# A change to a kernel

A Trainium2 kernel in raw Bass. Each change is traced through the code before it is run; then its result is given, and at the end why.

## The inputs

From the reference program:

~~~python
kernel_name = 'mk_conv_attn_hybrid_d2_conv_nchw512_r4_e61d72'
~~~

The reference program's inputs, by name, type and shape:

~~~text
x: float32 [32, 128, 32, 32]
L0_conv_norm_w: float32 [128]
L0_conv_norm_b: float32 [128]
L0_conv_qkv_w: float32 [384, 128]
L0_conv_qkv_b: float32 [384]
L0_conv_proj_w: float32 [128, 128]
L0_conv_proj_b: float32 [128]
L1_attn_wq_s: float32 [128, 128]
L1_attn_wk_s: float32 [128, 128]
L1_attn_wv_r: float32 [128, 32]
L1_attn_wq_r: float32 [128, 128]
L1_attn_wk_ret: float32 [16, 16]
L1_attn_w_out: float32 [128, 128]
L1_ffn_qidx: int32 [128, 128]
L1_ffn_scales: float32 [1024]
L1_ffn_W: float32 [128, 128]
~~~

## The kernel

This version passes the check below. Parts that the changes do not touch are left out, as marked.

~~~python
from contextlib import ExitStack
import numpy as np
import concourse.bass as bass
from concourse import mybir
F32 = mybir.dt.float32
F32R = mybir.dt.float32r
I32 = mybir.dt.int32
ALU = mybir.AluOpType
ACT = mybir.ActivationFunctionType
AXIS = mybir.AxisListType
P = 128
HALF = 512
HEADS = 8
HEAD_DIM = 16
RETRIEVERS = 2
PAIRS = HEADS // 2
GROUP = 4
QUAD = 32
GROUPS_L0 = 8
EPS = 1e-5
EXP_ARG_MAX = 80.0
NF4 = [-1.0, -0.6961928009986877, -0.5250730514526367, -0.39491748809814453, -0.28444138169288635,
       -0.18477343022823334, -0.09105003625154495, 0.0, 0.07958029955625534, 0.16093020141124725,
       0.24611230194568634, 0.33791524171829224, 0.44070982933044434, 0.5626170039176941,
       0.7229568362236023, 1.0]
NF4_BLOCK = 16
VECTOR_LINKS = 36
BANKS = 6
VECTOR_LOAD = {"turn_den": 0.4, "gate_arg": 2.2, "retrieve": 1.6, "out1": 3.5, "ffn": 2, "ln2_stats": 1.5,
               "ln1_stats": 1.5, "ln1_apply": 0.3, "ln2_apply": 0.3, "q0": 2.2, "k0": 2.2, "q1": 2, "k1": 2,
               "x_tokens": 2, "value0": 1.2, "max0": 2, "norm_stats": 2}
LAST_STEP_LOAD = 5
TENSOR_LOAD = {"den": 1.8, "turn_den": 0.9, "turn_u": 0.5, "rqk": 1.7, "mixed_channels": 0.9, "out1": 1.7, "ln2_channels": 0.9,
               "ffn": 1.7, "result": 0.9, "score0": 0.9, "value0": 1.75, "ln1_channels": 0.9, "q1": 1.7, "k1": 1.7,
               "rv": 1.7, "q0": 1.7, "k0": 1.7, "v0": 1.7, "max0": 0.45, "x_tokens": 0.9, "max_rows0": 0.9,
               "max_rows1": 0.45, "values": 0.95}
VALUES_AT = 0.3
SCORES_AT = 0.08
SCORES_SPREAD = 0.18
AHEAD = {"TAIL": -1, "HEAD": 0, "FRONT": 1, "NEXT": 2}
def banks_of(stage):
    return {
        "norm_group_mean": 1, "norm_group_var": 1, "q0": 2, "k0": 2, "v0": 2, "max0": 2, "max_rows0": 2,
        "score0": 1, "x_tokens": 2, "value0": 1, "ln1_channels": 2, "q1": 2, "k1": 2, "rv": 2,
        "scores": 1, "max1": 1, "max_rows1": 1, "rqk": 2, "den": 1, "mixed_channels": 2, "out1": 2,
        "ln2_channels": 2, "ffn": 2, "result": 2,
    }.get(stage, 0)
def schedule():
    steps = [[] for _ in range(32)]
    def put(step, image, stage, arg=0):
        steps[step].append((image, stage, arg))
    for phase in range(4):
        start = 8 * ((phase + 1) % 4)
        image = "HEAD" if phase < 3 else "TAIL"
        put(start + 1, image, "evict_u", phase)
        put(start + 1, image, "den", phase)
        turn = start + (2 if phase == 3 else 3)
        put(turn, image, "turn_den", phase)
        put(turn, image, "turn_u", phase)
        put(turn, image, "gate_arg", phase)
        put(turn + 1, image, "gate", phase)
        put(turn + 1, image, "retrieve", phase)
    put(1, "HEAD", "take_values")
    put(3, "HEAD", "rqk")
    put(4, "TAIL", "mixed_channels")
    put(5, "TAIL", "out1")
    put(5, "TAIL", "ln2_stats")
    for n in range(4):
        put(7 + n // 2, "TAIL", "ln2_apply", n)
        put(18, "FRONT", "ln1_apply", n)
    put(9, "TAIL", "ln2_channels")
    put(10, "TAIL", "ffn")
    put(12, "TAIL", "result")
    for n, step in enumerate((29, 30, 30, 31, 31, 0, 0, 1, 8, 9, 10, 11, 11, 12, 12, 13)):
        put(step, "NEXT" if step > 16 else "FRONT", "score0", n)
    for n, step in enumerate((2, 4, 6, 7, 13, 14, 15, 16)):
        put(step, "FRONT", "value0", n)
    put(16, "FRONT", "ln1_stats")
    put(19, "FRONT", "ln1_channels")
    put(20, "FRONT", "q1")
    put(21, "FRONT", "k1")
    put(23, "FRONT", "rv")
    put(15, "NEXT", "norm_stats")
    put(18, "NEXT", "norm_group_mean")
    put(19, "NEXT", "norm_group_var")
    put(20, "NEXT", "norm_apply")
    put(21, "NEXT", "q0")
    put(22, "NEXT", "k0")
    put(24, "NEXT", "v0")
    for n, step in enumerate((23, 23, 23, 24, 24, 25, 26, 26)):
        put(step, "NEXT", "max0", n)
    put(26, "NEXT", "x_tokens")
    put(28, "NEXT", "max_rows0")
    in_turn = []
    for phase in range(4):
        eight = range(8 * phase, 8 * phase + 8)
        ahead = (phase + 1) % 4
        image = "HEAD" if ahead else "FRONT"
        load = [sum(VECTOR_LOAD.get(stage, 0) for _, stage, _ in steps[step]) for step in eight]
        load[7] += LAST_STEP_LOAD
# ... lines 101 to 105 left out
        for n, step in enumerate(eight):
            maxima = [(image, "max1", (ahead, use)) for use in range(first, first + count[n])]
            first += count[n]
            early = [other for other in steps[step] if other[1] in ("gate", "evict_u", "take_values")]
            placed = [(0.0, one) for one in early]
            total = sum(TENSOR_LOAD.get(stage, 0) for _, stage, _ in steps[step]) or 1
            at = 0.0
            for one in steps[step]:
                if one[1] == "max_rows0":
                    placed.append((0.95, one))
                elif one[1] == "ln1_apply":
                    placed.append((0.1 + 0.22 * one[2], one))
                elif one[1] == "ln2_apply":
                    placed.append(((0.5, 0.65, 0.15, 0.35)[one[2]], one))
                elif one not in early:
                    placed.append((at / total, one))
                    at += TENSOR_LOAD.get(one[1], 0)
            behind = ("HEAD", "values", step - 1) if step else ("TAIL", "values", 31)
            placed.append((VALUES_AT if n else 0.02, behind))
# ... lines 125 to 132 left out
    def __init__(self):
        self.taken = 0
        self.looped = 0
    def take(self):
        bank, before = self.taken % BANKS, self.taken // BANKS + self.looped
        self.taken += 1
        return bank, before
    def skip(self, stage):
        self.taken += banks_of(stage)
class Links:
    def __init__(self, sem):
        self.sem = sem
        self.count = 0
        self.looped = 0
    def next(self):
        self.count += 1
        return self.count + self.looped
def wait(engine, sem, value):
    if not isinstance(value, int) or value > 0:
        engine.wait_ge(sem, value)
def in_order(engine, steps, images, stages, banks=None, links=None, first=None):
    def image_of(b, kinds):
        if first:
            first(b)
        for step in steps:
            for kind, stage, arg in step:
                if kind in kinds:
                    if stage in stages:
                        stages[stage](b + AHEAD[kind], arg)
                    elif banks:
                        banks.skip(stage)
    image_of(-2, ("NEXT",))
    image_of(-1, ("FRONT", "NEXT"))
    image_of(0, ("HEAD", "FRONT", "NEXT"))
    banks_per_image = sum(banks_of(stage) for step in steps for _, stage, _ in step)
    assert banks_per_image % BANKS == 0
    before = links.count if links else 0
    with engine.Fori(1, images - 2) as b:
        if banks:
            banks.looped = (b - 1) * (banks_per_image // BANKS)
        if links:
            links.looped = (b - 1) * VECTOR_LINKS
        image_of(b, tuple(AHEAD))
    if links:
        assert links.count - before == VECTOR_LINKS, links.count - before
        links.looped = (images - 4) * VECTOR_LINKS
    if banks:
        banks.looped = (images - 4) * (banks_per_image // BANKS)
    image_of(images - 2, ("HEAD", "TAIL", "FRONT"))
    image_of(images - 1, ("HEAD", "TAIL"))
    image_of(images, ("TAIL",))
def build(nc, x, norm_w, norm_b, qkv_w, qkv_b, proj_w, proj_b, wq_s, wk_s, wv_r, wq_r, wk_ret, w_out,
          qidx, scales, ffn_w, y):
    images, _, height, width = x.shape
    tokens = height * width
    tiles = tokens // P
    halves = tokens // HALF
    tiles_per_half = HALF // P
    scale0 = float(P) ** -0.5
    scale1 = float(HEAD_DIM) ** -0.5
    ring = 4
    phases = (HEADS // GROUP) * halves
    steps_per_image = phases * tiles
    adds = tiles - 2
    uses_per_phase = GROUP * tiles_per_half * halves
    stack_incs = 16 * 3 * 3 * (PAIRS // 2)
    x_dram = x.rearrange("b c h w -> b c (h w)")
    y_dram = y.rearrange("b c h w -> b c (h w)")
    with ExitStack() as ctx:
        def sb(name, shape, dtype=F32):
            return ctx.enter_context(nc.sbuf_tensor(name, shape, dtype))
        def psum(name, shape):
            return ctx.enter_context(nc.psum_tensor(name, shape, F32))
        def sem(name):
            return ctx.enter_context(nc.semaphore(name))
        ps_u = psum("ps_u", [P, HALF])
        ps_tok = psum("ps_tok", [P, HALF])
        ps_bank = psum("ps_bank", [P, BANKS, HALF])
        ident = sb("ident", [P, P])
        group_mean = sb("group_mean", [P, P])
        ones = sb("ones", [P, P])
        first_row = sb("first_row", [P, P], F32R)
        p0 = sb("p0", [P, tiles, HALF])
        setup_tiles = p0[:, :, :].rearrange("p a (b n) -> p (a b) n", n=P)
        qkv_rows = setup_tiles[:, 0:3, :]
        proj_rows, ffn_rows, wq_r_sb, wk_ret_blocks = (setup_tiles[:, n, :] for n in range(3, 7))
        bias_v, proj_bias, q_value, lora, lora_part = (setup_tiles[:, n, :] for n in range(7, 12))
        q_index = setup_tiles[:, 12, :].bitcast(I32)
# ... lines 221 to 228 left out
        wv_r_sb = sb("wv_r_sb", [P, RETRIEVERS * HEAD_DIM])
        wv_sb = sb("wv_sb", [P, 4, QUAD])
        w_out_sb = sb("w_out_sb", [P, P])
        norm_cols = sb("norm_cols", [P, 2])
# ... lines 233 to 262 left out
        rqk = sb("rqk", [P, tiles, P])
        p1 = sb("p1", [P, ring, GROUP, HALF])
        p_sum = sb("p_sum", [P, GROUP, HALF])
# ... lines 266 to 292 left out
        with nc.Block() as block:
            @block.sync
            def _(sp):
# ... lines 296 to 305 left out
                for to, source in loads:
                    sp.dma_start(to, source).then_inc(weights_loaded, 16)
                with nc.allow_non_contiguous_dma(reason="384 biases, once"):
                    sp.dma_start(qkv_bias[:, :], qkv_b.rearrange("(t o) -> o t", o=P)).then_inc(weights_loaded, 16)
# ... lines 310 to 316 left out
                def link(instruction):
                    instruction.then_inc(links.sem, 1)
                    pool.wait_ge(links.sem, links.next())
# ... lines 320 to 369 left out
                def link(instruction):
                    instruction.then_inc(links.sem, 1)
                    dve.wait_ge(links.sem, links.next())
# ... lines 373 to 399 left out
        def all_images():
# ... lines 401 to 411 left out
            value0_added = sem("value0_added")
            rqk_ready = sem("rqk_ready")
            den_inv_ready = sem("den_inv_ready")
            out1_added = sem("out1_added")
            dve_link = sem("dve_link")
            moments_ready = sem("moments_ready")
            spread_ready = sem("spread_ready")
            var_ready = [sem(f"var{n}_ready") for n in range(3)]
            rstd_ready = [sem(f"rstd{n}_ready") for n in range(3)]
            h_ready = sem("h_ready")
            hi_ready = [sem(f"hi{n}_ready") for n in range(2)]
            lo_ready = [sem(f"lo{n}_ready") for n in range(2)]
            v0_ready = sem("v0_ready")
            p0_ready = sem("p0_ready")
            x_used = sem("x_used")
            shift_ready = [sem(f"shift{n}_ready") for n in range(2)]
            normed_ready = [sem(f"normed{n}_ready") for n in range(2)]
            channels_ready = [sem(f"channels{n}_ready") for n in range(3)]
            rv_next_ready = sem("rv_next_ready")
            rv_ready = sem("rv_ready")
            p1_ready = sem("p1_ready")
            p1_summed = sem("p1_summed")
            values_done = sem("values_done")
            u_evicted = sem("u_evicted")
            p_sum_used = sem("p_sum_used")
            den_evicted = sem("den_evicted")
            gate_arg_ready = sem("gate_arg_ready")
            gate_exp_ready = sem("gate_exp_ready")
            mixed_ready = sem("mixed_ready")
            result_ready = sem("result_ready")
            out_ready = sem("out_ready")
            maxed = [sem(f"maxed{n}") for n in range(2)]
            max_ready = [sem(f"max{n}_ready") for n in range(2)]
            max_row_ready = [sem(f"max_row{n}_ready") for n in range(2)]
            stacked = [sem(f"stacked{n}") for n in range(2)]
            def sync_program(sp):
                def load(b):
                    wait(sp, x_used, halves * b)
                    sp.dma_start(x_sb[:, :], x_dram[bass.ds(b, 1), :, :].rearrange("b c n -> (b c) n"))\
                      .then_inc(x_loaded, 16)
                def stack(b, group):
                    sp.wait_ge(lo_ready[1], 2 * halves * (b + 1))
                    wait(sp, p1_ready, GROUP * (steps_per_image * (b - 1) + (group + 1) * steps_per_image // 2))
                    for pair in range(group * PAIRS // 2, (group + 1) * PAIRS // 2):
                        for part, (q_part, k_part) in enumerate(((q_hi, k_hi), (q_hi, k_lo), (q_lo, k_hi))):
                            sp.dma_start(q_stack[part * QUAD:(part + 1) * QUAD, pair, :].bitcast(F32),
                                         q_part[1][pair * QUAD:(pair + 1) * QUAD, :].bitcast(F32))\
                              .then_inc(stacked[group], 16)
                            for n in range(2):
                                at, row = pair * QUAD + n * HEAD_DIM, part * QUAD + n * HEAD_DIM
                                sp.dma_start(k_stack[row:row + HEAD_DIM, 2 * pair + n, :].bitcast(F32),
                                             k_part[1][at:at + HEAD_DIM, :].bitcast(F32))\
                                  .then_inc(stacked[group], 16)
                def store(b):
                    sp.wait_ge(out_ready, halves * (b + 1))
                    sp.dma_start(y_dram[bass.ds(b, 1), :, :].rearrange("b c n -> (b c) n"), out_sb[:, :])\
                      .then_inc(stored, 16)
                def hold(b):
                    sp.wait_ge(value0_added, tiles * (b + 1))
                    wait(sp, tokens_taken, 16 * b)
                    sp.dma_start(t_held[:, :, :], t_front[:, :, :]).then_inc(tokens_held, 16)
                def take(b):
                    sp.wait_ge(tokens_held, 16 * (b + 1))
                    wait(sp, out_ready, halves * b)
                    sp.dma_start(t_core[:, :, :], t_held[:, :, :]).then_inc(tokens_taken, 16)
                load(0)
# ... lines 478 to 501 left out
                take(images - 1)
                store(images - 1)
                sp.wait_ge(stored, 16 * (images + 1))
            def gpsimd_program(pool):
                def rstd0(b, arg):
                    pool.wait_ge(var_ready[0], b + 1)
                    pool.tensor_tensor(scale_shift0[:, 0:1], group0[:, 3:4], minus_half[:, 0:1], ALU.pow)\
                        .then_inc(rstd_ready[0], 1)
                def rstd_shift(n):
                    def stage(b, arg):
                        pool.wait_ge(var_ready[n + 1], b + 1)
                        pool.tensor_tensor(rstd1[:, n, :], var1[:, n, :], minus_half[:, 0:tiles], ALU.pow)\
                            .then_inc(rstd_ready[n + 1], 1)
                        pool.wait_ge(rstd_ready[n + 1], b + 1)
                        pool.tensor_tensor(shift1[:, n, :], mean1[:, n, :], rstd1[:, n, :], ALU.mult)\
                            .then_inc(shift_ready[n], 1)
                    return stage
                pool.memset(start_mark[:, :], 0.0).then_inc(stored, 16)
                def add_weights(b, step):
                    phase, key_tile = divmod(step, tiles)
                    if not 1 <= key_tile <= adds:
                        return
                    pool.wait_ge(p1_ready, GROUP * (steps_per_image * b + step + 1))
                    if key_tile == 1:
                        wait(pool, p_sum_used, phases * b + phase)
                    else:
                        pool.wait_ge(p1_summed, adds * (phases * b + phase) + key_tile - 1)
                    before = p1[:, (step - 1) % ring, :, :] if key_tile == 1 else p_sum[:, :, :]
                    pool.tensor_tensor(p_sum[:, :, :], before, p1[:, step % ring, :, :], ALU.add)\
                        .then_inc(p1_summed, 1)
                in_order(pool, steps, images, {"values": add_weights, "norm_group_var": rstd0,
                                               "ln1_stats": rstd_shift(0), "ln2_stats": rstd_shift(1)})
            def tensor_program(pe):
                banks = Banks()
                readers = []
                uses_before = []
                def open_bank(reader, value, *awaited):
                    bank, _ = banks.take()
                    if len(readers) >= BANKS and not any(readers[-BANKS][0] is sem for sem in awaited):
                        pe.wait_ge(*readers[-BANKS])
                    readers.append((reader, value))
                    return ps_bank[:, bank, :], bank_filled[bank]
                def first_of_image(b):
                    looped = not isinstance(b, int)
                    if looped or b == 0:
                        uses_before.append(len(readers))
                    if looped or b == images - 2:
                        image_0 = readers[slice(*uses_before)]
                        for reader, value in image_0[-BANKS:]:
                            each = sum(other is reader for other, _ in image_0)
                            readers.append((reader, value + (b - 1) * each))
                def group_mean_of(b, arg):
                    pe.wait_ge(moments_ready, b + 1)
                    out, filled = open_bank(spread_ready, 2 * (b + 1))
                    pe.matmul(out[:, 0:2], group_mean[:, :], moment0[:, :], start=True, stop=True)\
                      .then_inc(filled, 1)
                def group_var_of(b, arg):
                    pe.wait_ge(spread_ready, 2 * (b + 1))
                    out, filled = open_bank(var_ready[0], b + 1)
                    pe.matmul(out[:, 0:1], group_mean[:, :], spread0[:, :], start=True, stop=True)\
                      .then_inc(filled, 1)
                def project(weight, source, ready, count, reader, per_image, order):
                    def stage(b, arg):
                        pe.wait_ge(ready, count * (b + 1))
                        for half in range(halves):
                            out, filled = open_bank(reader, per_image * b + order + half + 1, ready)
                            pe.matmul(out, weight, source[:, half * HALF:(half + 1) * HALF],
                                      start=True, stop=True).then_inc(filled, 1)
                    return stage
                def project_tokens(weight, source, ready, count, reader):
                    def stage(b, arg):
                        pe.wait_ge(ready, count * (b + 1))
                        for half in range(halves):
                            out, filled = open_bank(reader, halves * b + half + 1, ready)
                            for i in range(tiles_per_half):
                                at = half * HALF + i * P
                                last = pe.matmul(out[:, i * P:(i + 1) * P], source[:, at:at + P], weight,
                                                 start=True, stop=True)
                            last.then_inc(filled, 1)
                    return stage
                def project_values(b, arg):
                    pe.wait_ge(channels_ready[0], halves * (b + 1))
                    for half in range(halves):
                        out, filled = open_bank(rv_next_ready, halves * b + half + 1, channels_ready[0])
                        for i in range(tiles_per_half):
                            at = (half * tiles_per_half + i) * P
                            last = pe.matmul(out[:, i * QUAD:i * QUAD + P], channels[:, at:at + P],
                                             wv_sb[:, :, :].rearrange("c a n -> c (a n)"), start=True, stop=True)
                        last.then_inc(filled, 1)
                def turn(source, ready, count, reader):
                    def stage(b, arg):
                        pe.wait_ge(ready, count * (b + 1))
                        for half in range(halves):
                            out, filled = open_bank(reader, halves * b + half + 1, ready)
                            for i in range(tiles_per_half):
                                last = pe.transpose(out[:, i * P:(i + 1) * P],
                                                    source[:, half * tiles_per_half + i, :], ident[:, :])
                            last.then_inc(filled, 1)
                    return stage
                def max0(b, i):
                    if i == 0:
                        pe.wait_ge(lo_ready[0], 2 * halves * (b + 1))
                    for half in range(halves):
                        out, filled = open_bank(maxed[0], halves * (tiles * b + i) + half + 1,
                                                *((lo_ready[0],) if i == 0 else ()))
                        pe.matmul(out, q_hi[0][:, i * P:(i + 1) * P], k_hi[0][:, half * HALF:(half + 1) * HALF],
                                  start=True, stop=True).then_inc(filled, 1)
                def max_rows0(b, arg):
                    pe.wait_ge(max_ready[0], b + 1)
                    for half in range(halves):
                        out, filled = open_bank(max_row_ready[0], halves * b + half + 1)
                        for i in range(tiles_per_half):
                            last = pe.transpose(out[0:QUAD, i * P:(i + 1) * P],
                                                max_cols0[:, half * tiles_per_half + i, :], ident[:, :])
                        last.then_inc(filled, 1)
                def score0(b, n):
                    half, key_tile = divmod(n, tiles)
                    if n == 0:
                        pe.wait_ge(max_row_ready[0], halves * (b + 1))
                    out, filled = open_bank(p0_ready, halves * tiles * b + n + 1, *((max_row_ready[0],) if n == 0 else ()))
                    keys, queries = slice(key_tile * P, (key_tile + 1) * P), slice(half * HALF, (half + 1) * HALF)
                    pe.matmul(out, k_hi[0][:, keys], q_hi[0][:, queries], start=True, stop=False)
                    pe.matmul(out, k_hi[0][:, keys], q_lo[0][:, queries], start=False, stop=False)
                    pe.matmul(out, first_row[:, :], max_row0[:, queries], start=False, stop=False)
                    pe.matmul(out, k_lo[0][:, keys], q_hi[0][:, queries], start=False, stop=True).then_inc(filled, 1)
                def value0(b, query_tile):
                    awaited = ()
                    if query_tile % tiles_per_half == 0:
# ... lines 630 to 632 left out
                        awaited = (v0_ready, p0_ready)
                    out, filled = open_bank(value0_added, tiles * b + query_tile + 1, *awaited)
                    at = query_tile % tiles_per_half * P
                    for key_tile in range(tiles):
                        last = pe.matmul(out[:, 0:P + 1], p0[:, key_tile, at:at + P], v0[:, key_tile, :],
                                         start=(key_tile == 0), stop=(key_tile == tiles - 1))
                    last.then_inc(filled, 1)
                def max1(b, arg):
                    phase, use = arg
                    group, q_half = divmod(phase, halves)
                    if use == 0:
                        pe.wait_ge(stacked[group], stack_incs * (b + 1))
                    i, n, half = use // (GROUP * halves), use // halves % GROUP, use % halves
                    head, at = group * GROUP + n, (q_half * tiles_per_half + i) * P
                    out, filled = open_bank(maxed[1], uses_per_phase * (phases * b + phase) + use + 1)
                    pe.matmul(out, q_stack[0:3 * QUAD, head // 2, at:at + P],
                              k_stack[0:3 * QUAD, head, half * HALF:(half + 1) * HALF],
                              start=True, stop=True).then_inc(filled, 1)
                def max_rows1(b, phase):
                    pe.wait_ge(max_ready[1], phases * b + phase + 1)
                    out, filled = open_bank(max_row_ready[1], phases * b + phase + 1)
                    for i in range(tiles_per_half):
                        last = pe.transpose(out[0:QUAD, i * P:(i + 1) * P], max_cols1[:, i, :], ident[:, :])
                    last.then_inc(filled, 1)
                def scores(b, arg):
                    step, n = arg
                    phase, key_tile = divmod(step, tiles)
                    group, half = divmod(phase, halves)
                    queries, keys = slice(half * HALF, (half + 1) * HALF), slice(key_tile * P, (key_tile + 1) * P)
                    awaited = ()
                    if key_tile == 0 and n == 0:
                        pe.wait_ge(max_row_ready[1], phases * b + phase + 1)
                        awaited = (max_row_ready[1],)
                    out, filled = open_bank(p1_ready, GROUP * (steps_per_image * b + step) + n + 1, *awaited)
                    head = GROUP * group + n
                    pe.matmul(out, k_stack[:, head, keys], q_stack[:, head // 2, queries], start=True, stop=True)\
                      .then_inc(filled, 1)
                def sum_values(b, step):
                    phase, key_tile = divmod(step, tiles)
                    if step == 0:
                        pe.wait_ge(rv_ready, b + 1)
                    if key_tile == 0:
                        wait(pe, u_evicted, phases * b + phase)
                    pe.wait_ge(p1_ready, GROUP * (steps_per_image * b + step + 1))
                    for n in range(GROUP):
                        last = pe.matmul(ps_u[n * QUAD:(n + 1) * QUAD, :], rv[:, key_tile, :],
                                         p1[:, step % ring, n, :], start=(key_tile == 0),
                                         stop=(key_tile == tiles - 1))
                    last.then_inc(values_done, 1)
                def den(b, phase):
                    pe.wait_ge(p1_summed, adds * (phases * b + phase + 1))
                    out, filled = open_bank(den_evicted, phases * b + phase + 1)
                    last_weights = p1[:, (phase * tiles + tiles - 1) % ring, :, :]
                    for source in (p_sum, last_weights):
                        for n in range(GROUP):
                            last = pe.matmul(out[n * QUAD:(n + 1) * QUAD, :], ones[:, 0:QUAD], source[:, n, :],
                                             start=(source is p_sum), stop=(source is last_weights))
                        last.then_inc(p_sum_used if source is p_sum else filled, 1)
                def turn_den(b, phase):
                    pe.wait_ge(den_evicted, phases * b + phase + 1)
                    wait(pe, mixed_ready, phases * b + phase)
                    for i in range(tiles_per_half):
                        last = pe.transpose(ps_tok[:, i * P:(i + 1) * P], den_sb[:, i * P:(i + 1) * P], ident[:, :])
                    last.then_inc(turned_den, 1)
                def turn_u(b, phase):
                    pe.wait_ge(u_evicted, phases * b + phase + 1)
                    pe.wait_ge(den_inv_ready, phases * b + phase + 1)
                    for i in range(tiles_per_half):
                        last = pe.transpose(ps_tok[:, i * P:(i + 1) * P], u_sb[:, i * P:(i + 1) * P], ident[:, :])
                    last.then_inc(turned_u, 1)
                stages = {
                    "norm_group_mean": group_mean_of, "norm_group_var": group_var_of,
                    "q0": project(qk_w[:, 0, :], work, h_ready, 1, lo_ready[0], 2 * halves, 0),
                    "k0": project(qk_w[:, 1, :], work, h_ready, 1, lo_ready[0], 2 * halves, halves),
                    "v0": project_tokens(value_w[:, :], work, h_ready, 1, v0_ready),
                    "max0": max0, "max_rows0": max_rows0, "score0": score0,
                    "x_tokens": turn(x_sb[:, :].rearrange("c (i n) -> c i n", n=P), x_loaded, 16, x_used),
                    "value0": value0,
                    "ln1_channels": turn(work_tok, normed_ready[0], 4, channels_ready[0]),
                    "q1": project(wq_sb[:, :], channels, channels_ready[0], halves, lo_ready[1], 2 * halves, 0),
                    "k1": project(wk_sb[:, :], channels, channels_ready[0], halves, lo_ready[1], 2 * halves, halves),
                    "rv": project_values,
                    "max1": max1, "max_rows1": max_rows1,
                    "rqk": project_tokens(gate_w[:, :], channels, channels_ready[0], halves, rqk_ready),
                    "scores": scores, "values": sum_values, "den": den, "turn_den": turn_den, "turn_u": turn_u,
                    "mixed_channels": turn(mixed, mixed_ready, phases, channels_ready[1]),
                    "out1": project_tokens(w_out_sb[:, :], channels, channels_ready[1], halves, out1_added),
                    "ln2_channels": turn(work_tok, normed_ready[1], 4, channels_ready[2]),
                    "ffn": project_tokens(ffn_w_sb[:, :], channels, channels_ready[2], halves, result_ready),
                    "result": turn(t_core, result_ready, halves, out_ready),
                }
                in_order(pe, steps, images, stages, banks, first=first_of_image)
            def scalar_program(act):
                banks = Banks()
                def read_bank():
                    bank, before = banks.take()
                    act.wait_ge(bank_filled[bank], before + 1)
                    return ps_bank[:, bank, :]
                def halves_to(of_half, ready):
                    def stage(b, arg):
                        for half in range(halves):
                            bank = read_bank()
                            to, columns = of_half(half)
                            act.copy(to, columns(bank)).then_inc(ready, 1)
                    return stage
                def norm_group_mean(b, arg):
                    bank = read_bank()
                    act.activation(spread0[:, :], bank[:, 0:1], ACT.Square, scale=float(2 * halves), bias=minus_sum0[:, :])\
                       .then_inc(spread_ready, 1)
                    act.copy(group0[:, 0:1], bank[:, 0:1]).then_inc(group_read, 1)
                    act.activation(group0[:, 1:2], bank[:, 1:2], ACT.Identity, bias=eps_col[:, :])\
                       .then_inc(spread_ready, 1)
                def norm_group_var(b, arg):
                    bank = read_bank()
                    act.wait_ge(spread_ready, 2 * (b + 1))
                    act.activation(group0[:, 3:4], bank[:, 0:1], ACT.Identity, scale=1.0 / (2 * halves) ** 2,
                                   bias=group0[:, 1:2])\
                       .then_inc(var_ready[0], 1)
# ... lines 751 to 764 left out
                def upper_part(to, layer):
                    def stage(b, arg):
                        if layer:
                            for group in range(2):
                                wait(act, stacked[group], stack_incs * b)
                        for half in range(halves):
                            bank = read_bank()
                            at = slice(half * HALF, (half + 1) * HALF)
                            bias = 0.0 if layer else qkv_bias[:, (0 if to is q_hi[0] else 1):(1 if to is q_hi[0] else 2)]
                            act.activation(to[:, at], bank, ACT.Identity, bias=bias)\
                               .then_inc(hi_ready[layer], 1)
                    return stage
                def v0_part(half):
                    return (v0[:, half * tiles_per_half:(half + 1) * tiles_per_half, 0:P],
                            lambda bank: bank.rearrange("p (i c) -> p i c", c=P))
                def channels_part(half):
                    return channels[:, half * HALF:(half + 1) * HALF], lambda bank: bank
                def rv_values(b, arg):
                    for half in range(halves):
                        columns = read_bank()[:, 0:tiles_per_half * QUAD].rearrange("p (i n) -> p i n", n=QUAD)
                        act.copy(rv_next[:, half * tiles_per_half:(half + 1) * tiles_per_half, :], columns)\
                           .then_inc(rv_next_ready, 1)
                def score0(b, n):
                    if n % tiles == 0:
                        wait(act, value0_added, tiles_per_half * (halves * b + n // tiles))
                    act.activation(p0[:, n % tiles, :], read_bank(), ACT.Exp, scale=scale0).then_inc(p0_ready, 1)
                def max_rows0(b, arg):
                    for half in range(halves):
                        act.copy(max_row0[0:QUAD, half * HALF:(half + 1) * HALF], read_bank()[0:QUAD, :])\
                           .then_inc(max_row_ready[0], 1)
                def max_rows1(b, phase):
                    group, half = divmod(phase, halves)
                    pairs = slice(group * GROUP // 2, (group + 1) * GROUP // 2)
                    act.copy(q_stack[3 * QUAD:, pairs, half * HALF:(half + 1) * HALF],
                             read_bank()[0:QUAD, :].unsqueeze(1).broadcast_to([QUAD, GROUP // 2, HALF]))\
                       .then_inc(max_row_ready[1], 1)
                def rqk_part(half):
                    return (rqk[:, half * tiles_per_half:(half + 1) * tiles_per_half, :],
                            lambda bank: bank.rearrange("p (i c) -> p i c", c=P))
                def normalise(n, source):
                    def stage(b, part):
                        if part == 0:
                            act.wait_ge(shift_ready[n], b + 1)
                        for i in range(part * tiles // 4, (part + 1) * tiles // 4):
                            last = act.activation(work_tok[:, i, :], source[:, i, :], ACT.Identity,
                                                  scale=rstd1[:, n, i:i + 1], bias=shift1[:, n, i:i + 1])
                        last.then_inc(normed_ready[n], 1)
                    return stage
                def take_values(b, arg):
                    act.wait_ge(rv_next_ready, halves * (b + 1))
                    wait(act, values_done, steps_per_image * b)
                    act.copy(rv[:, :, :], rv_next[:, :, :]).then_inc(rv_ready, 1)
                def weights(b, arg):
                    step, n = arg
                    done = steps_per_image * b + step
                    if n == 0:
                        wait(act, values_done, done - ring + 1)
                        phase, key_tile = divmod(step - ring, tiles)
                        if key_tile <= adds:
                            wait(act, p1_summed, adds * (phases * b + phase) + max(key_tile, 1))
                        else:
                            wait(act, den_evicted, phases * b + phase + 1)
                    act.activation(p1[:, step % ring, n, :], read_bank(), ACT.Exp, scale=scale1)\
                       .then_inc(p1_ready, 1)
                def evict_u(b, phase):
                    act.wait_ge(values_done, tiles * (phases * b + phase + 1))
                    act.copy(u_sb[:, :], ps_u[:, :]).then_inc(u_evicted, 1)
                def den(b, phase):
                    act.copy(den_sb[:, :], read_bank()).then_inc(den_evicted, 1)
                def gate(b, phase):
                    act.wait_ge(gate_arg_ready, phases * b + phase + 1)
                    act.activation(gate_exp[:, :, 0], gate_top[:, :], ACT.Exp, scale=-scale1)\
                       .then_inc(gate_exp_ready, 1)
                def result(b, arg):
                    act.wait_ge(stored, 16 * (b + 1))
                    for half in range(halves):
                        bank = read_bank()
                        act.copy(out_sb[:, half * HALF:(half + 1) * HALF], bank)\
                           .then_inc(out_ready, 1)
                stages = {
                    "norm_group_mean": norm_group_mean, "norm_group_var": norm_group_var, "norm_apply": norm_apply,
                    "q0": upper_part(q_hi[0], 0), "k0": upper_part(k_hi[0], 0),
                    "v0": halves_to(v0_part, v0_ready), "score0": score0,
                    "ln1_channels": halves_to(channels_part, channels_ready[0]),
                    "q1": upper_part(q_hi[1], 1), "k1": upper_part(k_hi[1], 1),
                    "rv": rv_values,
                    "max_rows0": max_rows0, "max_rows1": max_rows1, "take_values": take_values,
                    "ln1_apply": normalise(0, t_front), "ln2_apply": normalise(1, t_core),
                    "rqk": halves_to(rqk_part, rqk_ready), "den": den,
                    "scores": weights, "evict_u": evict_u, "gate": gate,
                    "mixed_channels": halves_to(channels_part, channels_ready[1]),
                    "ln2_channels": halves_to(channels_part, channels_ready[2]), "result": result,
                }
                in_order(act, steps, images, stages, banks)
            def vector_program(dve):
                banks, links = Banks(), Links(dve_link)
                def link(instruction):
                    instruction.then_inc(links.sem, 1)
                    dve.wait_ge(links.sem, links.next())
                def read_bank():
                    bank, before = banks.take()
                    dve.wait_ge(bank_filled[bank], before + 1)
                    return ps_bank[:, bank, :]
                def norm_stats(b, arg):
                    dve.wait_ge(x_loaded, 16 * (b + 1))
                    for half in range(halves):
                        dve.bn_stats(stat0[:, half, :], x_sb[:, half * HALF:(half + 1) * HALF])\
                           .then_inc(moment_link, 1)
                    dve.wait_ge(moment_link, halves * (b + 1))
                    dve.tensor_reduce(minus_sum0[:, :], stat0[:, :, 1:6:3], AXIS.XY, ALU.add, negate=True)
                    dve.bn_aggr(moment0[:, :], stat0[:, :, :]).then_inc(moments_ready, 1)
                def lower_part(hi, lo, layer):
# ... lines 877 to 891 left out
                def max0(b, i):
                    for half in range(halves):
                        dve.tensor_reduce(max_part0[:, i, half:half + 1], read_bank(), AXIS.X, ALU.max)\
                           .then_inc(maxed[0], 1)
                    if i == tiles - 1:
                        dve.wait_ge(maxed[0], halves * tiles * (b + 1))
                        dve.tensor_reduce(max_cols0[:, :, 0], max_part0[:, :, :], AXIS.X, ALU.max, negate=True)\
                           .then_inc(max_ready[0], 1)
                def max1(b, arg):
                    phase, use = arg
                    i, n, half = use // (GROUP * halves), use // halves % GROUP, use % halves
                    dve.tensor_reduce(max_part1[:, i, n, half:half + 1], read_bank(), AXIS.X, ALU.max)\
                       .then_inc(maxed[1], 1)
                    if use == uses_per_phase - 1:
                        dve.wait_ge(maxed[1], uses_per_phase * (phases * b + phase + 1))
                        dve.tensor_reduce(max_cols1[:, :, 0:GROUP], max_part1[:, :, :, :], AXIS.X, ALU.max,
                                          negate=True).then_inc(max_ready[1], 1)
                def x_tokens(b, arg):
                    wait(dve, tokens_held, 16 * b)
                    for half in range(halves):
                        bank = read_bank()
                        at = slice(half * tiles_per_half, (half + 1) * tiles_per_half)
                        dve.tensor_tensor(t_front[:, at, :], bank.rearrange("p (i c) -> p i c", c=P),
                                          token_bias[:, :].unsqueeze(1).broadcast_to([P, tiles_per_half, P]),
                                          ALU.add).then_inc(x_used, 1)
# ... lines 917 to 930 left out
                def layer_norm_stats(n):
                    def stage(b, arg):
                        for i in range(tiles):
                            last = dve.bn_aggr(moment1[:, n, i, 0:2], stat1[:, n, i, :].rearrange("p (a c) -> p a c", a=1))
                        link(last)
                        dve.tensor_reduce(mean1[:, n, :], moment1[:, n, :, 0:1], AXIS.X, ALU.add, negate=True)
                        dve.tensor_reduce(var1[:, n, :], moment1[:, n, :, 1:3], AXIS.X, ALU.add)\
                           .then_inc(var_ready[n + 1], 1)
                    return stage
                def turn_den(b, phase):
                    dve.wait_ge(turned_den, phases * b + phase + 1)
                    den_rows = ps_tok[:, :].rearrange("p (m r) -> p m r", r=QUAD)[:, :, 0]
                    dve.reciprocal(den_inv[:, :], den_rows).then_inc(den_inv_ready, 1)
                u_rows = ps_tok[:, :].rearrange("p (m r) -> p m r", r=QUAD)
                wide = [P, tiles_per_half * GROUP, HEAD_DIM]
                def gate_arg(b, phase):
                    group, half = divmod(phase, halves)
                    if phase == 0:
                        dve.wait_ge(rqk_ready, halves * (b + 1))
                    dve.wait_ge(den_inv_ready, phases * b + phase + 1)
                    dve.wait_ge(turned_u, phases * b + phase + 1)
                    link(dve.tensor_tensor(u_rows, u_rows, den_inv[:, :].unsqueeze(2).broadcast_to(
                        [P, tiles_per_half * GROUP, QUAD]), ALU.mult))
# ... lines 954 to 958 left out
                    link(dve.tensor_reduce(gate_sum[:, :, 0], prod[:, 0, :, :], AXIS.X, ALU.add))
                    dve.tensor_reduce(gate_top[:, :], gate_sum[:, :, :], AXIS.X, ALU.max).then_inc(gate_arg_ready, 1)
                def retrieve(b, phase):
                    group, half = divmod(phase, halves)
                    dve.wait_ge(gate_exp_ready, phases * b + phase + 1)
                    link(dve.tensor_reduce(gate_den[:, :], gate_exp[:, :, :], AXIS.X, ALU.add))
                    link(dve.reciprocal(gate_part[:, :], gate_den[:, :]))
                    link(dve.tensor_tensor(prod[:, 1, :, :], u_rows[:, :, HEAD_DIM:],
                                           gate_part[:, :].unsqueeze(2).broadcast_to(wide), ALU.mult))
                    if phase == 0:
                        wait(dve, channels_ready[1], halves * b)
                    to = mixed[:, half * tiles_per_half:(half + 1) * tiles_per_half,
                               group * GROUP * HEAD_DIM:(group + 1) * GROUP * HEAD_DIM]
# ... lines 972 to 1006 left out
                def _(sp):
                    sync_program(sp)
                @block.gpsimd
                def _(pool):
                    gpsimd_program(pool)
                @block.tensor
                def _(pe):
                    tensor_program(pe)
                @block.scalar
                def _(act):
                    scalar_program(act)
                @block.vector
                def _(dve):
                    vector_program(dve)
        all_images()
_INS = ["x", "L0_conv_norm_w", "L0_conv_norm_b", "L0_conv_qkv_w", "L0_conv_qkv_b", "L0_conv_proj_w",
        "L0_conv_proj_b", "L1_attn_wq_s", "L1_attn_wk_s", "L1_attn_wv_r", "L1_attn_wq_r", "L1_attn_wk_ret",
        "L1_attn_w_out", "L1_ffn_qidx", "L1_ffn_scales", "L1_ffn_W"]
def kernel(**inputs):
# ... lines 1026 to 1029 left out
    for name in _INS:
        a = np.ascontiguousarray(inputs[name])
        arrays[f"in_{name}"] = a
        args.append(nc.dram_tensor(f"in_{name}", a.shape, mybir.dt.from_np(a.dtype), kind="ExternalInput").ap())
    shape = inputs["x"].shape
    args.append(nc.dram_tensor("out_y", shape, F32, kind="ExternalOutput").ap())
    build(nc, *args)
    result = run_bass_kernel_spmd(nc, [arrays], core_ids=[0])
    return result.results[0]["out_y"]
~~~

## The check

Each version is built for the chip and then run in the instruction-level simulator with its race detector on. The run must end, and the outputs must be finite and agree with the reference within bounds. A version can fail by a data race, a semaphore race, a deadlock, NaN or inf, wrong values, a read of memory that it has not written, or a refusal by the build. The simulator fills memory that was never written with NaN and refuses most reads of bytes that still belong to an earlier tile. The race detector takes semaphore waits and drains, with what follows from them, as order. Queue order serves between TensorE's matmuls and transposes, except in the row-tile case below; on another engine it does not order a compute instruction's write after an earlier compute instruction's read, whatever the distance. It also counts as data races, when nothing orders them, two engines on one PSUM bank and 32-partition quadrant, reads included; two matmuls from different row tiles of one tiling mode into one bank and quadrant; and two Pool instructions in which different Q7 cores both read or both write the same 16 partitions, the cores being counted from each operand's start partition. A wait on an engine's compute instruction covers its earlier compute instructions. Most reads of SBUF or PSUM bytes last written under another tensor's name are refused, padding included.

## Change 1, to the kernel above

~~~diff
--- before.py
+++ after.py
@@ -30,7 +30,7 @@
                "ln1_stats": 1.5, "ln1_apply": 0.3, "ln2_apply": 0.3, "q0": 2.2, "k0": 2.2, "q1": 2, "k1": 2,
                "x_tokens": 2, "value0": 1.2, "max0": 2, "norm_stats": 2}
 LAST_STEP_LOAD = 5
-TENSOR_LOAD = {"den": 1.8, "turn_den": 0.9, "turn_u": 0.5, "rqk": 1.7, "mixed_channels": 0.9, "out1": 1.7, "ln2_channels": 0.9,
+TENSOR_LOAD = {"den": 0.9, "turn_den": 0.9, "turn_u": 0.5, "rqk": 1.7, "mixed_channels": 0.9, "out1": 1.7, "ln2_channels": 0.9,
                "ffn": 1.7, "result": 0.9, "score0": 0.9, "value0": 1.75, "ln1_channels": 0.9, "q1": 1.7, "k1": 1.7,
                "rv": 1.7, "q0": 1.7, "k0": 1.7, "v0": 1.7, "max0": 0.45, "x_tokens": 0.9, "max_rows0": 0.9,
                "max_rows1": 0.45, "values": 0.95}
@@ -53,24 +53,24 @@
         start = 8 * ((phase + 1) % 4)
         image = "HEAD" if phase < 3 else "TAIL"
         put(start + 1, image, "evict_u", phase)
-        put(start + 1, image, "den", phase)
-        turn = start + (2 if phase == 3 else 3)
+        put(start + 2, image, "den", phase)
+        turn = start + (3 if phase == 3 else 4)
         put(turn, image, "turn_den", phase)
         put(turn, image, "turn_u", phase)
         put(turn, image, "gate_arg", phase)
         put(turn + 1, image, "gate", phase)
         put(turn + 1, image, "retrieve", phase)
     put(1, "HEAD", "take_values")
-    put(3, "HEAD", "rqk")
-    put(4, "TAIL", "mixed_channels")
-    put(5, "TAIL", "out1")
-    put(5, "TAIL", "ln2_stats")
+    put(5, "HEAD", "rqk")
+    put(5, "TAIL", "mixed_channels")
+    put(6, "TAIL", "out1")
+    put(7, "TAIL", "ln2_stats")
     for n in range(4):
-        put(7 + n // 2, "TAIL", "ln2_apply", n)
+        put(8 + n // 2, "TAIL", "ln2_apply", n)
         put(18, "FRONT", "ln1_apply", n)
-    put(9, "TAIL", "ln2_channels")
-    put(10, "TAIL", "ffn")
-    put(12, "TAIL", "result")
+    put(10, "TAIL", "ln2_channels")
+    put(11, "TAIL", "ffn")
+    put(13, "TAIL", "result")
     for n, step in enumerate((29, 30, 30, 31, 31, 0, 0, 1, 8, 9, 10, 11, 11, 12, 12, 13)):
         put(step, "NEXT" if step > 16 else "FRONT", "score0", n)
     for n, step in enumerate((2, 4, 6, 7, 13, 14, 15, 16)):
@@ -193,7 +193,7 @@
     ring = 4
     phases = (HEADS // GROUP) * halves
     steps_per_image = phases * tiles
-    adds = tiles - 2
+    adds = tiles - 1
     uses_per_phase = GROUP * tiles_per_half * halves
     stack_incs = 16 * 3 * 3 * (PAIRS // 2)
     x_dram = x.rearrange("b c h w -> b c (h w)")
@@ -433,7 +433,6 @@
             p1_summed = sem("p1_summed")
             values_done = sem("values_done")
             u_evicted = sem("u_evicted")
-            p_sum_used = sem("p_sum_used")
             den_evicted = sem("den_evicted")
             gate_arg_ready = sem("gate_arg_ready")
             gate_exp_ready = sem("gate_exp_ready")
@@ -523,7 +522,7 @@
                         return
                     pool.wait_ge(p1_ready, GROUP * (steps_per_image * b + step + 1))
                     if key_tile == 1:
-                        wait(pool, p_sum_used, phases * b + phase)
+                        wait(pool, den_evicted, phases * b + phase)
                     else:
                         pool.wait_ge(p1_summed, adds * (phases * b + phase) + key_tile - 1)
                     before = p1[:, (step - 1) % ring, :, :] if key_tile == 1 else p_sum[:, :, :]
@@ -682,12 +681,10 @@
                 def den(b, phase):
                     pe.wait_ge(p1_summed, adds * (phases * b + phase + 1))
                     out, filled = open_bank(den_evicted, phases * b + phase + 1)
-                    last_weights = p1[:, (phase * tiles + tiles - 1) % ring, :, :]
-                    for source in (p_sum, last_weights):
-                        for n in range(GROUP):
-                            last = pe.matmul(out[n * QUAD:(n + 1) * QUAD, :], ones[:, 0:QUAD], source[:, n, :],
-                                             start=(source is p_sum), stop=(source is last_weights))
-                        last.then_inc(p_sum_used if source is p_sum else filled, 1)
+                    for n in range(GROUP):
+                        last = pe.matmul(out[n * QUAD:(n + 1) * QUAD, :], ones[:, 0:QUAD], p_sum[:, n, :],
+                                         start=True, stop=True)
+                    last.then_inc(filled, 1)
                 def turn_den(b, phase):
                     pe.wait_ge(den_evicted, phases * b + phase + 1)
                     wait(pe, mixed_ready, phases * b + phase)
@@ -820,10 +817,7 @@
                     if n == 0:
                         wait(act, values_done, done - ring + 1)
                         phase, key_tile = divmod(step - ring, tiles)
-                        if key_tile <= adds:
-                            wait(act, p1_summed, adds * (phases * b + phase) + max(key_tile, 1))
-                        else:
-                            wait(act, den_evicted, phases * b + phase + 1)
+                        wait(act, p1_summed, adds * (phases * b + phase) + max(key_tile, 1))
                     act.activation(p1[:, step % ring, n, :], read_bank(), ACT.Exp, scale=scale1)\
                        .then_inc(p1_ready, 1)
                 def evict_u(b, phase):
~~~

### Trace

1. The diff in order.
- `TENSOR_LOAD["den"]` 1.8 to 0.9: only positions inside a step.
- Schedule: `den` start+1 to start+2; turn stages start+3 to start+4 (phase 3: 2 to 3), and `gate`/`retrieve` follow. `rqk` 3 to 5, `mixed_channels` 4 to 5, `out1` 5 to 6, `ln2_stats` 5 to 7, `ln2_apply` 8 and 9, `ln2_channels` 10, `ffn` 11, `result` 13. Touched: `channels`, `rqk`, `mixed`, `ps_tok`, `work_tok`, `t_core`, the six-bank ring.
- `adds` 6 to 7: `p1_summed` counts.
- `p_sum_used` is removed; Pool waits on `den_evicted` at key tile 1.
- `den`: four matmuls from `p_sum` only.
- `weights`: one `p1_summed` wait for all key tiles.

2. Sizes: HALF is 512, and the NCHW512/1024-token shape with `stack_incs`, `phases = 2 * halves` and steps 0 to 31 gives tiles 8, halves 2, phases 4. So `adds` is 7 and `if not 1 <= key_tile <= adds` admits 1 to 7. Key 1 adds slots 0 and 1, key 2 adds slot 2, and key 7 adds slot 3. All eight tiles enter `p_sum` once, and `den` multiplies the total once with `start=True, stop=True`. The sum matches the old six adds plus the last tile.

3. `p1_summed` counts. Phase 0 of image 0: key 1 waits `den_evicted` 0 (skipped), key 2 waits 1, key 7 waits 6, reaching 7. `den` waits 7. Phase 1: key 2 waits 7+1 = 8. In image b, phase 3, `den` waits 7*(4b+4) = 28b+28. Seven increments a phase agree everywhere.

4. Is `p1` overwritten while Pool reads it? `weights` at step 4 (step-ring = 0) waits max(0,1) = 1, since add 1 reads tiles 0 and 1. Step 5 waits 1, step 8 (key 4) waits 4, step 11 (key 7) waits 7. At step 3 of image b, `divmod(-1, 8)` is (-1, 7): 7*(4b-1)+7 = 28b, the previous image's last add; at b = 0 this is zero and skipped. Steps 0 to 2 give negative values at b = 0. The tensor reader is covered by `wait(act, values_done, done - ring + 1)`. `den` no longer reads `p1`, so the dropped `den_evicted` branch guarded nothing that remains.

5. Is `p_sum` overwritten while `den` reads it? Key 1 of phase f waits `den_evicted` >= 4b+f. ACT increments that after `read_bank()` waited on `filled`, carried by the last of the four matmuls. The Trainium skill's TensorE page says matmuls start and complete in program order, so all four reads have ended. The write after Pool's own key 7 is ordered too: PE's `den` waited on that add. Key 1's inputs are covered by `p1_ready` for its step.

6. Deadlock through that wait? `values` of step 1 sits in step 2 at 0.3. `den` is the first put in its step, so it sits at 0.0. PE's `den` waits for Pool's key 7, which comes at 0.02 of local step 0. ACT's `den` comes after weights whose adds are keys up to about 7 of the old phase. The weights that first need new add 1 are local step 4. The exact lines placing `scores` are left out; even two steps ahead, they would follow `den` at 0.0 of step 2, and Pool's add needs only `p1_ready` of local step 1. Image boundary: HEAD b phase 0 needs 4b, supplied by TAIL phase 3 at step 2 of the same pass. No cycle.

7. PSUM in `den`: four outputs on partitions 0-31, 32-63, 64-95, 96-127 of one bank, each a full 128-row contraction. `first_mm` clears only the quadrant written, as the skill's PSUM page states. Each runs alone in its quadrant, so nothing is lost. `p_sum` is F32 like `ones`; legal.

8. `rqk` and `mixed_channels` now share step 5. Can `channels` be overwritten before `rqk` reads it? `rqk` is put first. Step 5 has no value0, score0 or phase stage: total 2.6, positions 0 and 0.65. ACT writes `channels` for the mix after the bank of the later transposes is filled, and PE completes in order, so `rqk` matmuls have read. `out1` at 6 reads it; `ln2_channels` at 10 overwrites through the same chain; `ffn` at 11; the next `ln1_channels` at 19.

9. The `rqk` buffer: TAIL phase 3's `gate_arg` moves to step 3 and reads the old image's values; ACT rewrites them at step 5. ACT's `gate` at step 4 waits `gate_arg_ready` 4b'+4, which follows those reads. HEAD's first `gate_arg` is at 12 and waits `rqk_ready`. Ordered. Part of `gate_arg` is left out, but its final increment is printed.

10. `ps_tok`, `den_sb`, `u_sb`. Turn steps are now 12, 20, 28 and 3; retrieves 13, 21, 29 and 4. `turn_den` waits `mixed_ready` 4b+phase, the previous retrieve. `mixed_channels` at 5 follows retrieve at 4. `evict_u` rewrites `u_sb` after `values_done` for matmuls that follow `turn_u` on PE; `den_sb` is rewritten after a bank filled later than `turn_den`. `retrieve` phase 0 at 13 waits `channels_ready[1]` from step 5. These close.

11. LN2 chain: `out1` at 6, position 0; `ln2_stats` is the first put of step 7, position 0. Pool's `rstd_shift(1)` waits `var_ready[2]` there, having already done adds through local step 5 (placed in step 6). Weights of step 7 need add 3, of step 8 add 4, so ACT is not held. `ln2_apply` in 8 and 9 waits `shift_ready[1]`, all four before `ln2_channels` at 10. How the left-out lines link `stat1` to the aggregation is unseen; every stage still runs once per image, so `VECTOR_LINKS` is kept.

12. `result` at 13 follows `ffn` at 11. `take(b)` waits `out_ready` 2b, and `out1` of image b comes a pass later at step 6. `hold` and `stack` depend on steps 16 and 21. The order of the calls in `sync_program` is partly left out; nothing printed puts a needed transfer between 12 and 13.

13. Bank ring: `den` still takes one bank, so the per-image count is unchanged and the `% BANKS` assert holds. Loop entry reuses the last six readers of image 0. `den` of phase 2 is at step 26, far from them; step 31 ends in scores, max1, score0 and `max_rows1`, whose per-image counts are complete in image 0. Skipped waits: at step 13 score0 is still put before value0, so its `p0_ready` wait covers them; `out1` covers `mixed_channels`.

14. `max1` counts are redistributed by `VECTOR_LOAD` in left-out lines; the max_rows1 order is printed only in part. `max_part1` reuse is ordered through `max_ready[1]`, PE's `max_rows1` and later fills.

15. Weighing: the riskiest new access is Pool's key-1 write of `p_sum`, closed by `wait(pool, den_evicted, phases * b + phase)`; next is ACT's `channels` write in step 5, closed by PE order and `filled`. No printed line yields a fault. The forecast is a pass, with residual risk in the left-out placement and sync order.

Verdict before the run: it passes the check (chance of passing: 87 in 100).

### Result

The version passed the check. It also gave the right result on a Trainium2 chip.

## Why change 1 passed

A near version failed with a data race:

~~~text
RaceCondition: Single-core race (core 0)
WRITE(rqk) without proper synchronization with prior op READ(rqk) which is DVE instruction #402, but this WRITE is only synchronized with DVE instructions through #398.
Prior Instruction I-9432 : DVE TensorTensor wait:S[dve_link]>=R[DVE_tmp_9429] out=[dt.float32@prod_set:[[512, 128], [1, 256]]] in=[dt.float32@ps_tok_set+16:[[512, 128], [32, 16], [1, 16]], dt.float32@rqk_set+576:[[1024, 128], [128, 4], [1, 64]]] op=AluOpType.mult  update:S[dve_link]++1
[cut]
~~~

From that version to this one:

~~~diff
--- before.py
+++ after.py
@@ -62,5 +62,5 @@
         put(turn + 1, image, "retrieve", phase)
     put(1, "HEAD", "take_values")
-    put(3, "HEAD", "rqk")
+    put(5, "HEAD", "rqk")
     put(5, "TAIL", "mixed_channels")
     put(6, "TAIL", "out1")
~~~

`rqk` could most easily have broken. `TAIL` phase 3 reads the previous image's values there, and `HEAD` rewrites the buffer in the same pass. The change puts phase 3's `gate_arg` at step 3 and `gate` at step 4. `put(5, "HEAD", "rqk")` keeps ACT's write behind `act.wait_ge(gate_arg_ready, phases * b + phase + 1)`. DVE gives that increment after the chain that reads `rqk`, and by the check's rule a wait on an engine's compute instruction covers its earlier compute instructions.

The near version differs only in `put(3, "HEAD", "rqk")`, so ACT wrote `rqk` before the wait in step 4. Its message names the write and a DVE multiply, I-9432 (#402), while the write is synchronized only through #398. The operand's `+576` is 4*128 + 64, so half 1 and group 1: phase 3.

In the passing kernel before the change, `rqk` also stood at step 3. There phase 3's turn was step 2 and its `gate` step 3, and `early` places `gate` at 0.0, ahead of `rqk`.

The adds, now seven a phase, are ordered as well: `wait(pool, den_evicted, phases * b + phase)` guards `p_sum`, and the `p1_summed` wait guards each `p1` slot. The version passed in the simulator and gave the right result on the chip.

The trace in hindsight. The forecast was right. Step 9 decided it: it placed phase 3's reads at step 3, `gate` at step 4 and the write at step 5, and closed the pair by `gate_arg_ready` 4b'+4. The near version's race confirms that the write at step 3, ahead of this wait, was not protected. Step 6 left the place of `scores` open, step 11 the link of `stat1`, step 12 the order of calls in `sync_program` and step 14 the spread of `max1`; those, and what step 13 said of the end of step 31, rested on left-out lines. The pass settles them for the simulator's check, and the chip run showed a right result.

To carry over. When a stage that reads a buffer moves later in a static schedule shared by several engines, check that the writer's engine still meets a wait on that reader before it overwrites the buffer, since the old protection may have been the position of another stage's wait.
